# A change to a kernel

A Trainium2 kernel in raw Bass. Each change is traced through the code before it is run; then its result is given, and at the end why.

## The inputs

From the reference program:

~~~python
kernel_name = 'mk_xattn_ffn_d2_seqx_r8_8733a9'
~~~

The reference program's inputs, by name, type and shape:

~~~text
x: float32 [8, 128, 128]
ctx_1024: float32 [8, 128, 128]
L0_xattn_wqg: float32 [128]
L0_xattn_bqg: float32 [128]
L0_xattn_wkg: float32 [128]
L0_xattn_bkg: float32 [128]
L0_xattn_wvg: float32 [128]
L0_xattn_bvg: float32 [128]
L0_xattn_wql: float32 [128]
L0_xattn_bql: float32 [128]
L0_xattn_wkl: float32 [128]
L0_xattn_bkl: float32 [128]
L0_xattn_wvl: float32 [128]
L0_xattn_bvl: float32 [128]
L0_xattn_wp: float32 [128]
L0_xattn_bp: float32 [128]
L0_ffn_sim_matrix: float32 [128, 16]
L0_ffn_gates: float32 [16]
L0_ffn_q_proj: float32 [16, 128, 64]
L0_ffn_k_proj: float32 [16, 128, 64]
L0_ffn_v_proj: float32 [16, 128, 64]
L0_ffn_o_proj: float32 [16, 64, 128]
L1_xattn_Wk: float32 [128, 128]
L1_xattn_bk: float32 [128]
L1_xattn_Wq: float32 [128, 128]
L1_xattn_bq: float32 [128]
L1_xattn_Wc: float32 [128, 128]
L1_xattn_bc: float32 [128]
L1_ffn_Wg: float32 [128, 8]
L1_ffn_W1: float32 [8, 128, 176]
L1_ffn_W2: float32 [8, 128, 176]
L1_ffn_W3: float32 [8, 176, 128]
L1_ffn_Ws1: float32 [128, 352]
L1_ffn_Ws2: float32 [128, 352]
L1_ffn_Ws3: float32 [352, 128]
~~~

## The kernel

This version passes the check below. Parts that the changes do not touch are left out, as marked.

~~~python
import math
from contextlib import ExitStack
import concourse.bass as bass
from concourse import mybir
F32 = mybir.dt.float32
F32R = mybir.dt.float32r
BF16 = mybir.dt.bfloat16
I32 = mybir.dt.int32
ALU = mybir.AluOpType
ACT = mybir.ActivationFunctionType
AX = mybir.AxisListType
NB = 8
T = 128
C = 128
H0, D0 = 4, 32
E0, HD = 16, 64
H1, D1 = 16, 8
E1, HID = 8, 176
HS = 2 * HID
HALF = NB // 2
EPS = 1e-5
NEG = -1e30
RUP = HS + E1 * HID
NSHARED = -(-HS // 128)
NROUTED = E1 * HID // 128
# ... lines 26 to 42 left out
def build(nc, x_d, ctx_d, ctxT_d, cols_d, rows_d, kv_d, wattn_d, wqkv_d, wo_d, wa_d, wb_d, wdn_d, wg_d, out_d):
    starts, ends = {}, {}
    with ExitStack() as ctx:
# ... lines 46 to 57 left out
        cx = sb("cx", [T, NB, C])
# ... lines 59 to 64 left out
        kv = sb("kv", [C, 4, D0])
# ... lines 66 to 71 left out
        wg = sb("wg", [C, E1])
        ident = sb("ident", [128, 128])
        identb = sb("identb", [128, 128], BF16)
        ones = sb("ones", [128, 128])
        causal = sb("causal", [T, T])
        orderi = sb("orderi", [128, E0], I32)
        order = sb("order", [128, E0])
        wp2 = sb("wp2", [C, 1])
        part16 = sb("part16", [128, E0])
        part8 = sb("part8", [128, E1])
        hmask = sb("hmask", [128, 4])
        sel = sb("sel", [128, E0, 128], BF16)
        sel2 = sb("sel2", [128, E0 // 2, 2, HD], BF16)
        selw = sb("selw", [128, E1, HID], BF16)
# ... lines 86 to 91 left out
        xna = sb("xna", [T, NB, C])
        xnb = sb("xnb", [T, NB, C])
        xn2T = sb("xn2T", [C, NB, T])
        xn4T = xn2T[:, :, :].rearrange("p b t -> p (b t)")
        kw = sb("kw", [C, 2, 2, HALF, D0])
        kb = sb("kb", [C, 2, D0])
# ... lines 98 to 145 left out
        sc = early[:, 0:512].rearrange("p (f v i e) -> p f v i e", f=2, v=2, i=HALF)
# ... lines 147 to 149 left out
        outT = xna[:, :, :].rearrange("p b c -> p (b c)").rearrange("p (h n) -> p h n", h=2)
# ... lines 151 to 160 left out
        PB = [ctx.enter_context(nc.psum_tensor(f"bank{i}", [128, 512], F32)) for i in range(8)]
        ld_x = [sem(f"ld_x{i}") for i in range(2)]
        ld_ctx = [sem(f"ld_ctx{i}") for i in range(2)]
# ... lines 164 to 170 left out
        c_id = sem("c_id"); c_ones = sem("c_ones"); c_pool = sem("c_pool"); pool_step = sem("pool_step")
        c_part = sem("c_part"); c_sel = sem("c_sel")
# ... lines 173 to 180 left out
        k1_ready = sem("k1_ready"); sim2_ready = sem("sim2_ready"); simsum_ready = sem("simsum_ready")
        ssq_ready = sem("ssq_ready"); simr_ready = sem("simr_ready"); simn_ready = sem("simn_ready")
        egate_ready = sem("egate_ready"); vT_ready = sem("vT_ready")
        xn1_ready = sem("xn1_ready"); s_ready = sem("s_ready"); sc_ready = sem("sc_ready"); sce_ready = sem("sce_ready")
        bd_ready = sem("bd_ready"); att_ready = sem("att_ready")
        xn2_ready = sem("xn2_ready"); xn2T_ps = sem("xn2T_ps"); xn2T_ready = sem("xn2T_ready")
# ... lines 187 to 210 left out
        def head_rows(h):
            return slice(D0 * h, D0 * h + D0)
# ... lines 213 to 241 left out
        def _(sp):
# ... lines 243 to 245 left out
            sp.dma_start(cx[:, bs(0), :], ctx_d[:, bs(0), :]).then_inc(ld_ctx[0], 16)
            sp.dma_start(xr[:, bs(1), :], x_d[:, bs(1), :]).then_inc(ld_x[1], 16)
            sp.dma_start(cx[:, bs(1), :], ctx_d[:, bs(1), :]).then_inc(ld_ctx[1], 16)
# ... lines 249 to 264 left out
        def _(pool):
            steps = [0]
            def link(ins):
                steps[0] += 1
                ins.then_inc(pool_step, 1)
                pool.wait_ge(pool_step, steps[0])
            link(nc.gpsimd.memset(ident[:, :], 0.0))
            nc.gpsimd.affine_select(out=ident[:, :], in_=ident[:, :], compare_op=ALU.not_equal, fill=1.0, base=0,
                                    pattern=[[-1, 128]], channel_multiplier=1).then_inc(c_id, 1)
            nc.gpsimd.memset(m16[:, :], -0.5).then_inc(c_pool, 1)
            nc.gpsimd.iota(orderi[:, :], [[-1, E0]], base=E0, channel_multiplier=0).then_inc(c_pool, 1)
            def power(dst, src, signal):
                nc.gpsimd.tensor_tensor(dst, src, m16[:, 0:src.shape[1]], ALU.pow).then_inc(signal, 1)
            def rstd_of(n, k, b0, b1):
                pool.wait_ge(ve_ready, n)
                power(rstd[:, k, b0:b1], ve[:, k, b0:b1], rstd_ready)
            pool.wait_ge(c_pool, 2)
            rstd_of(1, 0, 0, HALF)
            rstd_of(2, 0, HALF, NB)
            nc.gpsimd.memset(ex[:, :, :], 0.0).then_inc(zeroed, 1)
            pool.wait_ge(ld_vec, 16 * 6)
            for hf in range(2):
                pool.wait_ge(xn1_ready, hf + 1)
                nc.gpsimd.tensor_tensor(xr[:, bs(hf), :], xr[:, bs(hf), :], bc(rows[:, R_BP, :], 1, HALF), ALU.add).then_inc(xbp_ready, 1)
# ... lines 289 to 301 stand in the diff
                for g in range(2):
                    ins = nc.gpsimd.memset(diag(vm[:, p, 8 * g:8 * g + 8, :], 64), 1.0)
            link(ins)
            def fill_vm(b):
                if b >= 2:
                    pool.wait_ge(pv_done, 4 * (b - 1))
                for g in range(2):
                    ins = nc.gpsimd.tensor_copy(diag(vm[:, b % 2, 8 * g:8 * g + 8, :], 0),
                                                cx[:, b, 64 * g:64 * g + 64].rearrange("p (h i) -> p h i", i=D1))
                ins.then_inc(vm_ready, 1)
            def mask_k(b):
                pool.wait_ge(ks_ready, b + 1)
                if b >= 2:
                    pool.wait_ge(s3_ready, 4 * (b - 1))
                for g in range(4):
                    ins = nc.gpsimd.tensor_tensor(km[:, b % 2, g, :, :], bc(ks[:, b, g, :].bitcast(F32), 1, 4),
                                                  bc(hmask[:, :], 2, T), ALU.mult)
                ins.then_inc(km_ready, 1)
            def add_bc(b):
                pool.wait_ge(xn3_ready, b + 1)
                nc.gpsimd.tensor_tensor(xr[:, b, :], xr[:, b, :], rows[:, R_BC, :], ALU.add).then_inc(xbc_ready, 1)
            pool.wait_ge(ld_ctx[0], 16)
            pool.wait_ge(ld_ctx[1], 16)
            pool.wait_ge(c_part, 1)
# ... lines 326 to 366 left out
        def _(act):
            for h in range(H0):
                act.dma_start(kv[head_rows(h), :, :].rearrange("p v e -> p (v e)"), kv_d[h, :].partition_broadcast(D0)).then_inc(ld_vec, 16)
# ... lines 370 to 373 left out
                nc.scalar.activation(vT[:, v, :], cxT[:, :], ACT.Identity, bias=cols[:, b:b + 1],
                                     scale=cols[:, w:w + 1]).then_inc(vT_ready, 1)
            def exp_channels(hf):
                act.wait_ge(sc_ready, hf + 1)
                nc.scalar.activation(sc2[:, hf, :, :, :], sc[:, hf, :, :, :], ACT.Exp, scale=S0_SCALE).then_inc(sce_ready, 1)
            def take_xn2T(hf):
                act.wait_ge(xn2T_ps, hf + 1)
                nc.scalar.activation(xn2T[:, bs(hf), :].rearrange("p b t -> p (b t)"), PB[6 + hf][:, :], ACT.Copy).then_inc(xn2T_ready, 1)
            def gate_exp(hf):
                act.wait_ge(gin_ready, hf + 1)
                nc.scalar.activation(gex[:, 0:HALF, :], gin[:, 0:HALF, :], ACT.Exp).then_inc(gex_ready, 1)
            def take_rwT(hf):
                act.wait_ge(rwT_ps, hf + 1)
                nc.scalar.activation(rwT[:, bs(hf), :].rearrange("p b t -> p (b t)"), PB[7 if hf else 3][:, 0:256].bitcast(BF16), ACT.Copy).then_inc(rwT_ready, 1)
            exp_channels(0)
            act.wait_ge(c_part, 1)
            nc.scalar.activation(identb[:, :], ident[:, :], ACT.Copy)
# ... lines 391 to 397 stand in the diff
            take_rwT(0)
            def take_qkv(b):
                act.wait_ge(qkv_done, 4 * b + 4)
                if b >= 2:
                    act.wait_ge(aT_ps, b - 1)
                bank = PB[0 if b % 2 == 0 else 2]
                nc.scalar.activation(qk[:, b % 2, :], bank[:, 0:2 * HD], ACT.Copy)
                nc.scalar.activation(v2[:, b % 2, :, :], bc(bank[:, 2 * HD:3 * HD], 1, 2), ACT.Copy).then_inc(qk_ready, 1)
            def take_qkT(b):
                act.wait_ge(qkT_ps, b + 1)
                if b >= 2:
                    act.wait_ge(s2_ps, b - 1)
                nc.scalar.activation(qkT[:, b % 2, :, :].rearrange("p a t -> p (a t)"), PB[1][0:HD, 0:2 * T], ACT.Copy).then_inc(qkT_ready, 1)
            def exp2(b):
                act.wait_ge(s2_ready, b + 1)
                act.wait_ge(nmx_ready, b + 1)
                if b >= 2:
# ... lines 415 to 466 left out
                nc.scalar.activation(wdhi[0:n, ch, :], wdn[0:n, ch, :], ACT.Copy).then_inc(whi_ready, 1)
            def high_hidden(k):
                n = chunk_rows(k % NCH)
                act.wait_ge(hid_ready, k + 1)
                if k >= 3:
                    act.wait_ge(down_done, k - 2)
                nc.scalar.activation(hhi[0:n, k % 3, :], hid[0:n, k % 2, :], ACT.Copy).then_inc(hhi_ready, 1)
            def router_exp(hf):
                act.wait_ge(rin_ready, hf + 1)
                nc.scalar.activation(gex[:, 0:HALF, 0:E1], gin[:, 0:HALF, 0:E1], ACT.Exp).then_inc(rex_ready, 1)
            def take_wT(hf):
                act.wait_ge(wT_ps, hf + 1)
                nc.scalar.activation(wT[:, 512 * hf:512 * hf + 512], PB[router_bank(hf)][:, 0:256].bitcast(BF16), ACT.Copy).then_inc(wT_ready, 1)
            def silu(k):
                act.wait_ge(up_ready, k + 1)
                if k >= 2:
                    b_read(act, k - 2)
# ... lines 484 to 496 stand in the diff
                        exp2(b)
                    if s == 4 * b + 8:
                        take_ks(b)
                    if s == 4 * b + 9:
                        take_pT(b)
                    if s == 4 * b + 10:
                        take_aT(b)
                    if s == 4 * b + 16:
                        take_xn3T(b)
                    if s == 4 * b + 19:
                        take_qs(b)
                if 0 <= s - Q3 - 3 < 4 * NB:
                    take_exT(s - Q3 - 3)
                if 0 <= s - Q3 < 4 * NB:
                    exp3(s - Q3)
                for hf in range(2):
# ... lines 513 to 525 left out
        def _(dve):
            steps = [0]
            def link(ins):
                steps[0] += 1
                ins.then_inc(dve_step, 1)
                dve.wait_ge(dve_step, steps[0])
            V = nc.vector
            def stats(k, b0, b1):
# ... lines 534 to 539 left out
                V.tensor_scalar(ve[:, k, b0:b1], mv[:, k, b0:b1, 1], EPS, None, ALU.add).then_inc(ve_ready, 1)
            def normalise(dst, k, b0, b1, n, signal):
                dve.wait_ge(rstd_ready, n)
                for b in range(b0, b1):
                    ins = V.tensor_scalar(dst[:, b, :], xr[:, b, :], mv[:, k, b, 0:1], rstd[:, k, b:b + 1],
                                          ALU.subtract, ALU.mult)
                ins.then_inc(signal, 1)
            def greatest(l, vi, e, n):
                link(V.tensor_reduce(gv[:, vi, 0:n], l, AX.X, ALU.max))
                link(V.tensor_tensor(ga[:, 0:n, 0:e], l, bc(gv[:, vi, 0:n], 2, e), ALU.is_equal))
            def earliest(f, vi, e, n):
                link(V.tensor_tensor(ga[:, 0:n, 0:e], ga[:, 0:n, 0:e], bc(order[:, E0 - e:E0], 1, n), ALU.mult))
                link(V.tensor_reduce(gv[:, vi, 0:n], ga[:, 0:n, 0:e], AX.X, ALU.max))
                link(V.tensor_tensor(f, ga[:, 0:n, 0:e], bc(gv[:, vi, 0:n], 2, e), ALU.is_equal))
            def two_best(e, n, step):
# ... lines 555 to 559 left out
                if step == 2:
                    link(V.scalar_tensor_tensor(out=rest, in0=a, scalar=-1e30, in1=l, op0=ALU.mult, op1=ALU.add))
                    greatest(rest, 2, e, n)
                if step == 3:
                    earliest(b, 3, e, n)
                    link(V.tensor_tensor(a, a, b, ALU.add))
            def weigh(e, n, mask):
                p = rw[:, 0:n, 0:e]
                link(V.tensor_tensor(p, gex[:, 0:n, 0:e], mask, ALU.mult))
                link(V.tensor_reduce(gv[:, 4, 0:n], p, AX.X, ALU.add))
                link(V.reciprocal(gv[:, 5, 0:n], gv[:, 4, 0:n]))
                link(V.tensor_tensor(p, p, bc(gv[:, 5, 0:n], 2, e), ALU.mult))
            def three_parts(e, n, into, b0):
                p = rw[:, 0:n, 0:e]
                for j in range(3):
                    part = into[:, b0:b0 + n, j * e:j * e + e]
                    ins = V.tensor_copy(part, p)
                    if j < 2:
                        link(ins)
                        link(V.tensor_tensor(p, p, part, ALU.subtract))
                return ins
            link(V.memset(ones[:, :], 1.0))
            c_ones_done = V.memset(wp2[:, :], 0.0)
# ... lines 583 to 598 stand in the diff
            V.tensor_scalar(rows[:, R_BQ, :], rows[:, R_BQ, :], S1_SCALE, None, ALU.mult)
            V.tensor_scalar(kb[:, 0, :], kv[:, 1, :], float(T), None, ALU.mult)
            V.tensor_scalar(kb[:, 1, :], kv[:, 3, :], float(T), None, ALU.mult)
            V.tensor_tensor(sim2[:, :], sim, sim, ALU.mult).then_inc(sim2_ready, 1)
            def key_terms(hf):
                dve.wait_ge(k1_ready, hf + 1)
                for v in range(2):
                    ins = V.tensor_tensor(kw[:, hf, v, :, :], PB[1 + 2 * hf][:, 0:HALF * D0].rearrange("p (b e) -> p b e", e=D0),
                                          bc(kv[:, 2 * v, :], 1, HALF), ALU.mult)
                ins.then_inc(k1_used, 1)
                dve.wait_ge(k1_used, hf + 1)
                for v in range(2):
                    ins = V.tensor_tensor(kw[:, hf, v, :, :], kw[:, hf, v, :, :], bc(kb[:, v, :], 1, HALF), ALU.add)
                link(ins)
                for v, q in enumerate((BQG, BQL)):
                    V.tensor_scalar(kw[:, hf, v, :, :], kw[:, hf, v, :, :], cols[:, q:q + 1], None, ALU.mult)
            def channel_scores(hf):
                dve.wait_ge(s_ready, hf + 1)
                bank = PB[2 * hf]
                qk_sum = bank[:, 0:HALF * D0].rearrange("p (b e) -> p b e", e=D0)
                q_sum = bank[:, HALF * D0:HALF * D0 + HALF]
                for v in range(2):
                    V.tensor_tensor(sc[:, hf, v, :, :], qk_sum, bc(kv[:, 2 * v, :], 1, HALF), ALU.mult)
                for v in range(2):
                    ins = V.tensor_tensor(sc2[:, hf, v, :, :], bc(q_sum, 2, D0), bc(kv[:, 2 * v + 1, :], 1, HALF), ALU.mult)
                ins.then_inc(s_used, 1)
                dve.wait_ge(s_used, hf + 1)
                link(V.tensor_tensor(sc[:, hf, :, :, :], sc[:, hf, :, :, :], sc2[:, hf, :, :, :], ALU.add))
                for v, q in enumerate((WQG, WQL)):
                    ins = V.scalar_tensor_tensor(out=sc[:, hf, v, :, :], in0=sc[:, hf, v, :, :], scalar=cols[:, q:q + 1],
                                                 in1=kw[:, hf, v, :, :], op0=ALU.mult, op1=ALU.add)
                link(ins)
                w = sc[:, hf, :, :, :].rearrange("p v i e -> p (v i) e")
                link(V.tensor_reduce(cm[:, hf, :], w, AX.X, ALU.max))
                V.tensor_tensor(w, w, bc(cm[:, hf, :], 2, D0), ALU.subtract).then_inc(sc_ready, 1)
            def channel_softmax(hf):
                w = sc[:, hf, :, :, :].rearrange("p v i e -> p (v i) e")
                e = sc2[:, hf, :, :, :].rearrange("p v i e -> p (v i) e")
                dve.wait_ge(zeroed, 1)
                dve.wait_ge(sce_ready, hf + 1)
# ... lines 639 to 644 stand in the diff
                ins.then_inc(bd_ready, 1)
            def after_channels(hf):
                dve.wait_ge(att_ready, hf + 1)
                dve.wait_ge(xbp_ready, hf + 1)
                x = xr[:, bs(hf), :].rearrange("p b c -> p (b c)")
                V.tensor_tensor(x, x, PB[4 + hf][:, :], ALU.add).then_inc(x1_ready, 1)
                dve.wait_ge(x1_ready, hf + 1)
                stats(1, HALF * hf, HALF * hf + HALF)
            def norms(hf):
                n = hn[:, bs(hf)]
                link(V.tensor_tensor(n, rstd[:, 1, bs(hf)], rstd[:, 1, bs(hf)], ALU.mult))
                link(V.scalar_tensor_tensor(out=n, in0=n, scalar=float(C), in1=mv[:, 1, bs(hf), 1], op0=ALU.mult, op1=ALU.mult))
                V.tensor_scalar(n, n, 1e-24, None, ALU.max).then_inc(hn_ready, 1)
            def gate(hf, step):
                l, g0, mark = lg[:, 0:HALF, :], gv[:, 0, 0:HALF], f1[:, 0:HALF, :]
                if step == 0:
                    dve.wait_ge(lg_ps, hf + 1)
                    dve.wait_ge(rhn_ready, hf + 1)
                    V.tensor_tensor(l, PB[5 if hf else 1][:, 0:HALF * E0].rearrange("p (b e) -> p b e", e=E0),
                                    bc(rhn[:, bs(hf)], 2, E0), ALU.mult).then_inc(lg_used, 1)
                    dve.wait_ge(lg_used, hf + 1)
                    link(V.tensor_tensor(l, l, bc(sgate[:, :], 1, HALF), ALU.subtract))
                two_best(E0, HALF, step)
                if step == 4:
                    link(V.tensor_scalar(gv[:, 1, 0:HALF], g0, 0.0, None, ALU.is_le))
                    link(V.tensor_tensor(mark, mark, bc(gv[:, 1, 0:HALF], 2, E0), ALU.mult))
                    link(V.scalar_tensor_tensor(out=f2[:, 0:HALF, :], in0=l, scalar=0.0, in1=mark, op0=ALU.is_gt, op1=ALU.max))
                    link(V.tensor_scalar(g0, g0, 0.0, None, ALU.max))
                    V.scalar_tensor_tensor(out=gin[:, 0:HALF, :], in0=l, scalar=0.0, in1=bc(g0, 2, E0),
                                           op0=ALU.max, op1=ALU.subtract).then_inc(gin_ready, 1)
                if step == 5:
                    dve.wait_ge(gex_ready, hf + 1)
                    weigh(E0, HALF, f2[:, 0:HALF, :])
                if step == 6:
                    dve.wait_ge(zeroed, 2)
# ... lines 680 to 703 stand in the diff
                b, q = i // 4, i % 4
                dve.wait_ge(rb_ready, i + 1)
                if i >= 8:
                    dve.wait_ge(qkv_done, i - 7)
                V.tensor_tensor(hm[:, b % 2, 4 * q:4 * q + 4, :], bc(xn2T[:, b, :], 1, 4),
                                PB[4 if i % 2 == 0 else 6][:, :].rearrange("p (e t) -> p e t", e=4), ALU.mult).then_inc(hm_ready, 1)
            def split(src, dst, hi, lo):
                s4 = bc(src[:, :].rearrange("p (g c) -> p g c", g=4), 2, 2)
                link(V.tensor_copy(dst[:, :, hi, :].bitcast(F32R), s4))
                return V.tensor_tensor(dst[:, :, lo, :], s4, dst[:, :, hi, :], ALU.subtract)
            def split_k(b):
                dve.wait_ge(kp_ready, b + 1)
                V.tensor_tensor(kf[:, :], PB[3][:, 0:C], rows[:, R_BK, :], ALU.add).then_inc(kp_used, 1)
                dve.wait_ge(kp_used, b + 1)
                if b >= 1:
                    dve.wait_ge(ksT_ps, b)
                split(kf, ksp, slice(0, 4, 2), slice(1, 4, 2)).then_inc(ksp_ready, 1)
            def split_q(b):
# ... lines 722 to 724 left out
                link(V.scalar_tensor_tensor(out=qf[:, :], in0=PB[query_bank(b)][:, 0:C], scalar=S1_SCALE, in1=rows[:, R_BQ, :],
                                            op0=ALU.mult, op1=ALU.add))
                split(qf, qsp, slice(0, 2), slice(2, 4)).then_inc(qsp_ready, 1)
            def softmax2_max(b):
                dve.wait_ge(s2_ps, b + 1)
                V.tensor_tensor_reduce(s2[:, b % 2, :], PB[1][:, 0:T], causal[:, :], 1.0, NEG, ALU.add, ALU.max,
# ... lines 731 to 744 left out
            def after_mixture(b):
                dve.wait_ge(o_ready, b + 1)
                V.tensor_tensor(xr[:, b, :], xr[:, b, :], PB[5][:, 0:C], ALU.add).then_inc(x2_ready, 1)
                dve.wait_ge(x2_ready, b + 1)
                stats(2, b, b + 1)
            def softmax3(u):
# ... lines 751 to 753 left out
                V.tensor_reduce(mx3[:, u % 8, :], bank, AX.X, ALU.max, negate=True).then_inc(mx3_ready, 1)
# ... lines 755 to 763 left out
            def after_attention(b):
                dve.wait_ge(c_ready, b + 1)
                dve.wait_ge(xbc_ready, b + 1)
                V.tensor_tensor(xr[:, b, :], xr[:, b, :], PB[pv_bank(b)][:, 0:C], ALU.add).then_inc(x3_ready, 1)
                dve.wait_ge(x3_ready, b + 1)
                stats(3, b, b + 1)
            def route(hf, step):
                if step == 0:
                    dve.wait_ge(rt_ps, hf + 1)
                    V.tensor_copy(lg[:, 0:HALF, 0:E1], PB[router_bank(hf)][:, 0:HALF * E1].rearrange("p (b e) -> p b e", e=E1)).then_inc(rt_used, 1)
                    dve.wait_ge(rt_used, hf + 1)
                two_best(E1, HALF, step)
                if step == 3:
                    V.tensor_tensor(gin[:, 0:HALF, 0:E1], lg[:, 0:HALF, 0:E1], bc(gv[:, 0, 0:HALF], 2, E1), ALU.subtract).then_inc(rin_ready, 1)
            def route_weights(hf, step):
                if step == 0:
                    dve.wait_ge(rex_ready, hf + 1)
                    weigh(E1, HALF, f1[:, 0:HALF, 0:E1])
                if step == 1:
                    dve.wait_ge(zeroed, 3)
                    three_parts(E1, HALF, wparts, HALF * hf).then_inc(wparts_ready, 1)
# ... lines 785 to 788 left out
                dve.wait_ge(gated_ready, k + 1)
                if k >= 2:
                    dve.wait_ge(hlo_ready, k - 1)
                if not is_routed(k):
                    V.tensor_tensor(hid[0:n, k % 2, :], gated[0:n, k % 2, :], bank, ALU.mult).then_inc(hid_ready, 1)
                    return
                V.tensor_tensor(hid[:, k % 2, :], gated[:, k % 2, :], bank, ALU.mult).then_inc(prod_ready, 1)
                dve.wait_ge(prod_ready, n_routed(k))
                V.tensor_tensor(hid[:, k % 2, :], hid[:, k % 2, :], PB[3 if n_routed(k) % 2 == 1 else 4][:, :], ALU.mult).then_inc(hid_ready, 1)
            def low_down(ch):
                n = chunk_rows(ch)
                dve.wait_ge(whi_ready, ch + 1)
                V.tensor_tensor(wdlo[0:n, ch, :], wdn[0:n, ch, :], wdhi[0:n, ch, :].bitcast(F32), ALU.subtract).then_inc(wdlo_ready, 1)
            def result(hf):
                dve.wait_ge(down_done, NCH * (hf + 1))
                V.tensor_copy(outT[:, hf, :], PB[5 if hf else 6][:, :]).then_inc(out_ready, 1)
            scale_hidden(0)
# ... lines 806 to 813 stand in the diff
                    if s == 4 * b + 8:
                        softmax2_norm(b)
                    if s == 4 * b + 11:
                        mix(b, 0)
                    if s == 4 * b + 12:
                        mix(b, 1)
                    if s == 4 * b + 14:
                        after_mixture(b)
                    if s == 4 * b + 15:
                        normalise(xna, 2, b, b + 1, 5 + b, xn3_ready)
                    if s == 4 * b + 18:
                        split_q(b)
                    if s == 4 * b + 4:
                        split_k(b)
                if s + 2 < 4 * NB:
                    scale_hidden(s + 2)
                if 0 <= s - Q3 < 4 * NB:
                    softmax3(s - Q3)
                for b in range(NB):
                    if s == Q3 + 4 * b + 8:
                        divide(b)
                    if s == Q3 + 4 * b + 11:
                        after_attention(b)
                    if s == Q3 + 4 * b + 13:
                        normalise(xnb, 3, b, b + 1, 5 + NB + b, xn4_ready)
                for hf in range(2):
                    if 0 <= s - tail(hf) - 1 < 4:
                        route(hf, s - tail(hf) - 1)
                    if 0 <= s - tail(hf) - 6 < 2:
                        route_weights(hf, s - tail(hf) - 6)
                if 0 <= s - F4 + 2 < NCH:
                    low_down(s - F4 + 2)
                if 0 <= s - F4 < 2 * NCH:
                    hidden(s - F4)
                if s - F4 in (NCH + 3, 2 * NCH + 3):
                    result(0 if s - F4 == NCH + 3 else 1)
        @block.tensor
        def _(pe):
# ... lines 852 to 860 stand in the diff
                        r = head_rows(h)
# ... lines 862 to 875 stand in the diff
                    b = HALF * hf + i
                    for v in range(2):
                        last = mm(PB[4 + hf][:, C * i:C * i + C], vT[:, v, T * b:T * b + T], bd[:, hf, v, i, :],
                                  start=(v == 0), stop=(v == 1))
                last.then_inc(att_ready, 1)
            def turn_x2(hf):
                if hf == 1:
                    pe.wait_ge(ssq_ready, 1)
                pe.wait_ge(xn2_ready, hf + 1)
                for i in range(HALF):
                    last = tr(PB[6 + hf][:, T * i:T * i + T], xnb[:, HALF * hf + i, :], ident[:, :])
                last.then_inc(xn2T_ps, 1)
            def gate_logits(hf):
                pe.wait_ge(x1_ready, 2) if hf else pe.wait_ge(k1_used, 1)
                pe.wait_ge(xn2T_ready, hf + 1)
                for i in range(HALF):
                    last = mm(PB[5 if hf else 1][:, E0 * i:E0 * i + E0], xn2T[:, HALF * hf + i, :], simn[:, :], start=True, stop=True)
                last.then_inc(lg_ps, 1)
            def turn_rw(hf):
                pe.wait_ge(xn2T_ready, 2) if hf else pe.wait_ge(k1_used, 2)
                pe.wait_ge(parts_ready, hf + 1)
                for i in range(HALF):
                    last = tr(PB[7 if hf else 3][:, 0:256].bitcast(BF16)[:, T * i:T * i + T], parts[:, HALF * hf + i, :], identb[:, :])
# ... lines 899 to 910 stand in the diff
                b, q = i // 4, i % 4
                pe.wait_ge(rwT_ready, b // HALF + 1)
                if i == 0:
                    pe.wait_ge(x1_ready, 1)
                if i == 1:
                    pe.wait_ge(xn2T_ready, 1)
                if i >= 2:
                    pe.wait_ge(hm_ready, i - 1)
                for e in range(4):
                    last = mm(PB[4 if i % 2 == 0 else 6][:, T * e:T * e + T], sel[:, 4 * q + e, :], rwT[:, b, :],
                              start=True, stop=True)
                last.then_inc(rb_ready, 1)
            def project(i):
                b, q = i // 4, i % 4
                bank = PB[0 if b % 2 == 0 else 2]
                pe.wait_ge(hm_ready, i + 1)
                if i == 0:
# ... lines 928 to 933 left out
                for e in range(4 * q, 4 * q + 4):
                    last = mm(bank[:, 0:3 * HD], hm[:, b % 2, e, :], wqkv[:, e, :], start=(e == 0), stop=(e == E0 - 1))
                last.then_inc(qkv_done, 1)
            def turn_qk(b):
                pe.wait_ge(ks_ready, b) if b >= 1 else pe.wait_ge(lg_used, 1)
                pe.wait_ge(qk_ready, b + 1)
                tr(PB[1][0:HD, 0:T], qk[:, b % 2, 0:HD], ident[:, :])
                tr(PB[1][0:HD, T:2 * T], qk[:, b % 2, HD:2 * HD], ident[:, :]).then_inc(qkT_ps, 1)
            def scores2(b):
                pe.wait_ge(qkT_ready, b + 1)
                mm(PB[1][:, 0:T], qkT[:, b % 2, 0, :], qkT[:, b % 2, 1, :], start=True, stop=True).then_inc(s2_ps, 1)
            def turn_p(b):
                pe.wait_ge(kp_used, b + 2) if b + 1 < NB else pe.wait_ge(aT_ready, b)
                pe.wait_ge(pn_ready, b + 1)
                tr(PB[3][:, 0:T], pn[:, b % 2, :], ident[:, :]).then_inc(pT2_ps, 1)
            def attend2(b):
                pe.wait_ge(pT2_ready, b + 1)
                mm(PB[3][:, 0:T], v2[:, b % 2, :, :].rearrange("p j d -> p (j d)"), pT2[:, b % 2, :], start=True, stop=True).then_inc(aT_ps, 1)
            def project_k(b):
# ... lines 953 to 959 left out
                mm(PB[3][:, 0:C], cxT[:, T * b:T * b + T], wattn[:, 0, :], start=True, stop=True).then_inc(kp_ready, 1)
            def turn_k(b):
                pe.wait_ge(s2_ready, b + 1)
                pe.wait_ge(ksp_ready, b + 1)
                for g in range(4):
                    last = tr(PB[1][:, T * g:T * g + T], ksp[:, g, :, :].rearrange("p a c -> p (a c)"), ident[:, :])
                last.then_inc(ksT_ps, 1)
            def spread_pairs(b, i):
# ... lines 968 to 972 left out
                for r in range(4):
                    last = mm(PB[5][:, T * r:T * r + T], sel2[:, 4 * i + r, :, :].rearrange("p j d -> p (j d)"), rwT[:, b, :],
                              start=True, stop=True)
                last.then_inc(mixw_ready, 1)
            def project_o(b):
# ... lines 978 to 980 left out
                for r in range(E0 // 2):
                    last = mm(PB[5][:, 0:C], mixT[:, r, :], wo[:, r, :], start=(r == 0), stop=(r == E0 // 2 - 1))
                last.then_inc(o_ready, 1)
            def turn_x3(b):
# ... lines 985 to 991 left out
                tr(PB[query_bank(b)][:, 0:T], xna[:, b, :], ident[:, :]).then_inc(xn3T_ps, 1)
            def project_q(b):
                pe.wait_ge(xn3T_ready, b + 1)
                mm(PB[query_bank(b)][:, 0:C], xn3T[:, :], wattn[:, 1, :], start=True, stop=True).then_inc(qp_ready, 1)
            def turn_q(b):
                pe.wait_ge(qsp_ready, b + 1)
                for g in range(4):
                    last = tr(PB[query_bank(b)][:, T * g:T * g + T], qsp[:, g, :, :].rearrange("p a c -> p (a c)"), ident[:, :])
                last.then_inc(qsT_ps, 1)
            def scores3(u):
# ... lines 1002 to 1011 left out
                mm(PB[bank][:, :], qs[:, b, g, :], km[:, b % 2, g, :, :].rearrange("p j k -> p (j k)"),
                   start=True, stop=True).then_inc(s3_ready, 1)
            def turn_ex(v):
# ... lines 1015 to 1021 left out
                for j in range(4):
                    last = tr(PB[1 if v % 2 == 0 else 3][:, T * j:T * j + T], ex[:, v % 4, T * j:T * j + T], ident[:, :])
                last.then_inc(exT_ps, 1)
            def attend3(w):
# ... lines 1026 to 1035 left out
                for j in range(4):
                    h = 4 * g + j
                    last = mm(PB[pv_bank(b)][:, T * (g // 2):T * (g // 2) + T], vm[:, b % 2, h, :], exT[:, w % 4, T * j:T * j + T],
                              start=(h % 8 == 0), stop=(h % 8 == 7))
                last.then_inc(pv_done, 1)
            def project_c(b):
                pe.wait_ge(yT_ready, b + 1)
                mm(PB[pv_bank(b)][:, 0:C], yT[:, b % 2, :], wattn[:, 2, :], start=True, stop=True).then_inc(c_ready, 1)
            def turn_x4(hf):
                pe.wait_ge(x3_ready, NB) if hf else pe.wait_ge(qs_ready, NB)
                pe.wait_ge(xn4_ready, HALF * hf + HALF)
                for i in range(HALF):
                    last = tr(PB[router_bank(hf)][:, T * i:T * i + T], xnb[:, HALF * hf + i, :], ident[:, :])
                last.then_inc(xn4T_ps, 1)
            def router(hf):
# ... lines 1051 to 1053 left out
                for i in range(HALF):
                    b = HALF * hf + i
                    last = mm(PB[router_bank(hf)][:, E1 * i:E1 * i + E1], xn4T[:, T * b:T * b + T], wg[:, :], start=True, stop=True)
# ... lines 1057 to 1063 left out
            def up(k):
# ... lines 1065 to 1068 left out
                def three(bank, hi, lo):
                    for j, (w, x) in enumerate(((hi, x4hi), (hi, x4lo), (lo, x4hi))):
                        last = mm(bank[0:n, :], w[:, c0:c0 + n], x[:, cols4], start=(j == 0), stop=(j == 2))
# ... lines 1072 to 1084 left out
                if is_routed(k):
# ... lines 1086 to 1091 left out
                    last = mm(PB[3 if r % 2 == 1 else 4][:, :], selw[:, :, :].rearrange("p e j -> p (e j)")[:, c0 - HS:c0 - HS + 128],
                              wT[:, 512 * hf:512 * hf + 512], start=True, stop=True)
                last.then_inc(up_ready, 1)
            def down(k):
                hf, ch = k // NCH, k % NCH
                n = chunk_rows(ch)
                bank = PB[5 if hf else 6]
                pe.wait_ge(hlo_ready, k + 1)
                if ch == 0:
                    pe.wait_ge(wT_ready, hf + 1)
                if hf == 0:
                    pe.wait_ge(wdlo_ready, ch + 1)
                for j, (w, h) in enumerate(((wdhi, hhi), (wdhi, hlo), (wdlo, hhi))):
                    last = mm(bank[:, :], w[0:n, ch, :], h[0:n, k % 3, :], start=(ch == 0 and j == 0), stop=(ch == NCH - 1 and j == 2))
                last.then_inc(down_done, 1)
                if ch == 0:
                    pe.wait_ge(x3_ready, HALF * (hf + 1))
                    for i in range(HALF):
                        mm(bank[:, T * i:T * i + T], xr[:, HALF * hf + i, :], ident[:, :], start=False, stop=False)
# ... lines 1111 to 1117 stand in the diff
                        turn_qk(b)
                    if s == 4 * b + 6:
                        scores2(b)
                    if s == 4 * b + 8:
                        turn_k(b)
                    if s == 4 * b + 9:
                        turn_p(b)
                    if s == 4 * b + 10:
                        attend2(b)
                    if s == 4 * b + 11:
                        spread_pairs(b, 0)
                    if s == 4 * b + 12:
                        spread_pairs(b, 1)
                    if s == 4 * b + 13:
                        project_o(b)
                    if s == 4 * b + 16:
                        turn_x3(b)
# ... lines 1135 to 1164 left out
def kernel(**inputs):
# ... lines 1166 to 1172 left out
    laid = {
# ... lines 1174 to 1178 left out
        "kv": kvecs.reshape(4, H0, D0).transpose(1, 0, 2).reshape(H0, 4 * D0),
# ... lines 1180 to 1182 left out
        "wa": np.concatenate([a[fb + "Ws1"], a[fb + "W1"].transpose(1, 0, 2).reshape(C, E1 * HID)], axis=1),
        "wb": np.concatenate([a[fb + "Ws2"], a[fb + "W2"].transpose(1, 0, 2).reshape(C, E1 * HID)], axis=1),
        "wdn": np.concatenate([a[fb + "Ws3"], a[fb + "W3"].reshape(E1 * HID, C)], axis=0),
# ... lines 1186 to 1197 left out
~~~

## The check

Each version is built for the chip and then run in the instruction-level simulator with its race detector on. The run must end, and the outputs must be finite and agree with the reference within bounds. A version can fail by a data race, a semaphore race, a deadlock, NaN or inf, wrong values, a read of memory that it has not written, or a refusal by the build. The simulator fills memory that was never written with NaN and refuses most reads of bytes that still belong to an earlier tile.

## Change 1, to the kernel above

~~~diff
--- before.py
+++ after.py
@@ -289,13 +289,13 @@
             pool.wait_ge(ssq_ready, 1)
             power(sim2[:, :], sim2[:, :], simr_ready)
             nc.gpsimd.memset(parts[:, :, :], 0.0).then_inc(zeroed, 1)
+            link(nc.gpsimd.memset(causal[:, :], 0.0))
+            nc.gpsimd.affine_select(out=causal[:, :], in_=causal[:, :], compare_op=ALU.is_ge, fill=NEG, base=0,
+                                    pattern=[[-1, T]], channel_multiplier=1).then_inc(c_pool, 1)
             for hf in range(2):
                 rstd_of(3 + hf, 1, HALF * hf, HALF * hf + HALF)
                 pool.wait_ge(hn_ready, hf + 1)
                 power(rhn[:, bs(hf)], hn[:, bs(hf)], rhn_ready)
-            link(nc.gpsimd.memset(causal[:, :], 0.0))
-            nc.gpsimd.affine_select(out=causal[:, :], in_=causal[:, :], compare_op=ALU.is_ge, fill=NEG, base=0,
-                                    pattern=[[-1, T]], channel_multiplier=1).then_inc(c_pool, 1)
             nc.gpsimd.memset(wparts[:, :, :], 0.0).then_inc(zeroed, 1)
             link(nc.gpsimd.memset(vm[:, :, :, :], 0.0))
             for p in range(2):
@@ -391,7 +391,6 @@
             exp_channels(1)
             nc.scalar.activation(sel[:, :, :], bc(part16[:, :], 2, 128), ACT.Copy).then_inc(c_sel, 1)
             take_xn2T(0)
-            take_xn2T(1)
             nc.scalar.activation(sel2[:, :, :, :].rearrange("p r j d -> p (r j) d"), bc(part16[:, :], 2, HD), ACT.Copy)
             nc.scalar.activation(selw[:, :, :], bc(part8[:, :], 2, HID), ACT.Copy).then_inc(c_sel, 1)
             gate_exp(0)
@@ -484,13 +483,15 @@
                 n = chunk_rows(k % NCH)
                 nc.scalar.activation(gated[0:n, k % 2, :], PB[0 if k % 2 == 0 else 2][0:n, :], ACT.Silu).then_inc(gated_ready, 1)
             for s in range(LAST):
+                if s == 2:
+                    take_xn2T(1)
+                if s == 9:
+                    gate_exp(1)
+                if s == 12:
+                    take_rwT(1)
                 for b in range(NB):
                     if s == 4 * b + 4:
                         take_qkv(b)
-                    if b == 0 and s == 6:
-                        gate_exp(1)
-                    if b == 0 and s == 9:
-                        take_rwT(1)
                     if s == 4 * b + 5:
                         take_qkT(b)
                     if s == 4 * b + 7:
@@ -583,16 +584,11 @@
             c_ones_done.then_inc(c_ones, 1)
             dve.wait_ge(ld_x[0], 16)
             stats(0, 0, HALF)
+            dve.wait_ge(c_pool, 2)
+            V.tensor_copy(order[:, :], orderi[:, :])
+            normalise(xna, 0, 0, HALF, 1, xn1_ready)
             dve.wait_ge(ld_x[1], 16)
             stats(0, HALF, NB)
-            dve.wait_ge(c_id, 1)
-            V.tensor_reduce(part16[:, :], ident[:, 0:3 * E0].rearrange("p (m e) -> p e m", m=3), AX.X, ALU.add)
-            V.tensor_reduce(part8[:, :], ident[:, 0:3 * E1].rearrange("p (m e) -> p e m", m=3), AX.X, ALU.add)
-            V.tensor_reduce(hmask[:, :], ident[:, :].rearrange("p (g j i) -> p j g i", g=4, j=4), AX.XY, ALU.add).then_inc(c_part, 1)
-            normalise(xna, 0, 0, HALF, 1, xn1_ready)
-            normalise(xna, 0, HALF, NB, 2, xn1_ready)
-            dve.wait_ge(c_pool, 2)
-            V.tensor_copy(order[:, :], orderi[:, :])
             dve.wait_ge(ld_vec, 16 * 6)
             dve.wait_ge(c_ones, 1)
             V.tensor_scalar(wp2[:, :], cols[:, WP:WP + 1], 2.0, None, ALU.mult)
@@ -639,6 +635,8 @@
                 link(V.tensor_reduce(cs[:, hf, :], e, AX.X, ALU.add))
                 link(V.reciprocal(cs[:, hf, :], cs[:, hf, :]))
                 link(V.scalar_tensor_tensor(out=w, in0=e, scalar=wp2[:, 0:1], in1=bc(cs[:, hf, :], 2, D0), op0=ALU.mult, op1=ALU.mult))
+            def turn_heads(hf):
+                w = sc[:, hf, :, :, :].rearrange("p v i e -> p (v i) e")
                 for h in range(H0):
                     r = head_rows(h)
                     ins = V.transpose(bd[r, hf, :, :, r].rearrange("p v i e -> p (v i) e"), w[r, :, :])
@@ -680,24 +678,28 @@
                     three_parts(E0, HALF, parts, HALF * hf).then_inc(parts_ready, 1)
             dve.wait_ge(sim2_ready, 1)
             key_terms(0)
+            dve.wait_ge(c_id, 1)
+            V.tensor_reduce(part16[:, :], ident[:, 0:3 * E0].rearrange("p (m e) -> p e m", m=3), AX.X, ALU.add)
+            V.tensor_reduce(part8[:, :], ident[:, 0:3 * E1].rearrange("p (m e) -> p e m", m=3), AX.X, ALU.add)
+            V.tensor_reduce(hmask[:, :], ident[:, :].rearrange("p (g j i) -> p j g i", g=4, j=4), AX.XY, ALU.add).then_inc(c_part, 1)
             channel_scores(0)
-            key_terms(1)
+            normalise(xna, 0, HALF, NB, 2, xn1_ready)
+            channel_softmax(0)
+            turn_heads(0)
             dve.wait_ge(simsum_ready, 1)
             V.tensor_scalar(sim2[:, :], PB[7][:, 0:E0], 1e-24, None, ALU.max).then_inc(ssq_ready, 1)
-            channel_softmax(0)
+            key_terms(1)
             channel_scores(1)
             dve.wait_ge(egate_ready, 1)
             link(V.tensor_scalar(sgate[:, :], sgate[:, :], 1.0, None, ALU.add))
             V.reciprocal(sgate[:, :], sgate[:, :])
             after_channels(0)
             channel_softmax(1)
+            normalise(xnb, 1, 0, HALF, 3, xn2_ready)
+            norms(0)
             dve.wait_ge(simr_ready, 1)
             V.tensor_tensor(simn[:, :], sim, sim2[:, :], ALU.mult).then_inc(simn_ready, 1)
-            normalise(xnb, 1, 0, HALF, 3, xn2_ready)
-            norms(0)
-            after_channels(1)
-            normalise(xnb, 1, HALF, NB, 4, xn2_ready)
-            norms(1)
+            turn_heads(1)
             for step in range(7):
                 gate(0, step)
             def scale_hidden(i):
@@ -806,8 +808,15 @@
             scale_hidden(1)
             dve.wait_ge(c_pool, 3)
             for s in range(LAST):
-                if s in (1, 2, 3, 4, 5, 7, 8):
-                    gate(1, (1, 2, 3, 4, 5, 7, 8).index(s))
+                if s == 0:
+                    after_channels(1)
+                if s == 1:
+                    normalise(xnb, 1, HALF, NB, 4, xn2_ready)
+                    norms(1)
+                if 4 <= s < 9:
+                    gate(1, s - 4)
+                if 10 <= s < 12:
+                    gate(1, s - 5)
                 for b in range(NB):
                     if s == 4 * b + 7:
                         softmax2_max(b)
@@ -852,9 +861,16 @@
             mm = nc.tensor.matmul
             tr = nc.tensor.transpose
             pe.wait_ge(c_ones, 1)
-            for hf in range(2):
+            def sum_keys(hf):
+                pe.wait_ge(ld_ctx[hf], 16)
+                for i in range(HALF):
+                    b = HALF * hf + i
+                    for h in range(H0):
+                        r = head_rows(h)
+                        last = mm(PB[1 + 2 * hf][r, D0 * i:D0 * i + D0], ones[:, 0:D0], cx[:, b, r], start=True, stop=True)
+                last.then_inc(k1_ready, 1)
+            def sum_queries(hf):
                 pe.wait_ge(xn1_ready, hf + 1)
-                pe.wait_ge(ld_ctx[hf], 16)
                 for i in range(HALF):
                     b = HALF * hf + i
                     for h in range(H0):
@@ -862,14 +878,12 @@
                         mm(PB[2 * hf][r, D0 * i:D0 * i + D0], xna[:, b, r], cx[:, b, r], start=True, stop=True)
                         last = mm(PB[2 * hf][r, HALF * D0 + i:HALF * D0 + i + 1], xna[:, b, r], ones[:, 0:1], start=True, stop=True)
                 last.then_inc(s_ready, 1)
-                for i in range(HALF):
-                    b = HALF * hf + i
-                    for h in range(H0):
-                        r = head_rows(h)
-                        last = mm(PB[1 + 2 * hf][r, D0 * i:D0 * i + D0], ones[:, 0:D0], cx[:, b, r], start=True, stop=True)
-                last.then_inc(k1_ready, 1)
+            sum_keys(0)
+            sum_queries(0)
+            sum_keys(1)
             pe.wait_ge(sim2_ready, 1)
             mm(PB[7][:, 0:E0], ones[:, :], sim2[:, :], start=True, stop=True).then_inc(simsum_ready, 1)
+            sum_queries(1)
             def attend_channels(hf):
                 pe.wait_ge(bd_ready, hf + 1)
                 for i in range(HALF):
@@ -899,12 +913,10 @@
                 last.then_inc(rwT_ps, 1)
             pe.wait_ge(vT_ready, 2)
             attend_channels(0)
-            attend_channels(1)
             turn_x2(0)
             pe.wait_ge(simn_ready, 1)
             gate_logits(0)
-            turn_x2(1)
-            gate_logits(1)
+            attend_channels(1)
             pe.wait_ge(c_sel, 1)
             turn_rw(0)
             def spread(i):
@@ -1111,7 +1123,11 @@
             spread(0)
             spread(1)
             for s in range(LAST):
-                if s == 9:
+                if s == 2:
+                    turn_x2(1)
+                if s == 3:
+                    gate_logits(1)
+                if s == 12:
                     turn_rw(1)
                 for b in range(NB):
                     if s == 4 * b + 5:
~~~

### Trace

1. Hunks, in order.
 - Pool: the `causal` memset and select (`pool_step`, third `c_pool`) move ahead of the `rstd_of(3 + hf...)` loop.
 - ACT prologue: `take_xn2T(1)` leaves (PB[7], `xn2T`).
 - ACT loop: `take_xn2T(1)` at s=2, `gate_exp(1)` at 9, `take_rwT(1)` at 12.
 - DVE start: `order` copy and first `normalise` precede the second `stats`; `part16/part8/hmask` and second `normalise` leave.
 - DVE: `turn_heads` is split from `channel_softmax` (`sc`, `bd`, `bd_ready`).
 - DVE middle: reordered; `after_channels(1)`, `norms(1)` leave.
 - DVE loop: `after_channels(1)` at s=0, normalise/norms at 1, gate(1) steps 0-4 at 4..8, steps 5-6 at 10, 11.
 - PE: `sum_keys`/`sum_queries` split, PB[0..3]; `attend_channels(1)` after `gate_logits(0)`; `turn_x2(1)` at s=2, `gate_logits(1)` at 3, `turn_rw(1)` at 12.

2. Pool against the pre-loop `dve.wait_ge(c_pool, 3)`. DVE reaches it before s=0, and `norms(1)` now runs at s=1. Does Pool need `hn_ready` 2 first? No: the third `c_pool` increment now stands after `parts` and before `rstd_of(3,...)`. It requires only `ssq_ready` 1 and `xn1_ready` 2. The linked memset still precedes the select, so `pool_step` numbers stay sequential. `wait c_pool 2` can only be met by m16 and iota, since Pool itself waits for 2 before going on. The parts memset (`zeroed` 2) still precedes, so gate(0) step 6 is served.

3. DVE start. `stats(0,0,4)` gives `ve_ready` 1; Pool returns `rstd_ready` 1; `normalise(...,1,...)` waits 1 and raises `xn1_ready` to 1. Pool may then add BP to `xr` blocks 0..3 while DVE's second `stats` reads blocks 4..7: disjoint. `ve_ready` 2 follows, `rstd_ready` 2. The second normalise waits 2 and raises `xn1_ready` to 2 before Pool touches blocks 4..7. `orderi` is covered by `c_pool` 2; many linked DVE operations separate the `order` write from `earliest`.

4. Selectors. `ident` is read after `wait c_id 1`. ACT's `exp_channels(0)` needs `sc_ready` 1, then `c_part` 1: DVE issues c_part before `channel_scores(0)`, which waits only on PE. `identb`, `sel` and `selw` sit after that wait.

5. PE and DVE prologue, cycle test. PE: `sum_keys(0)` needs `ones` (c_ones 1, waited) and `ld_ctx[0]`; k1_ready 1. DVE `key_terms(0)` proceeds. `sum_queries(0)` needs xn1_ready 1, given; s_ready 1. `channel_scores(0)` proceeds. `sum_keys(1)`: k1_ready 2. `sim2_ready` 1 is already raised by DVE; simsum into PB[7]. `sum_queries(1)` waits xn1_ready 2, raised after channel_scores(0), which needs only s_ready 1. `channel_softmax(0)` needs zeroed 1 (raised before Pool's ld_vec wait) and sce_ready 1. Then simsum_ready, key_terms(1), channel_scores(1) with s_ready 2. No cycle.
 The `kw` multiplies in key_terms are unlinked, but `channel_scores` has a `link` on a later DVE instruction before it reads `kw`.

6. `turn_heads`. `sc` is written under `link`, so the transposes read completed data. For hf=1 the instructions between are normalise to `xnb`, norms to `hn`, and `simn`; none names `sc` or `bd`. The `zeroed` 1 wait precedes both calls.

7. Middle chain. PE `attend_channels(0)` (bd_ready 1) gives att_ready 1. DVE `after_channels(0)` gives x1_ready 1, ve_ready 3; xbp_ready 1 came from Pool. Pool: rstd_ready 3, then hn_ready 1 from `norms(0)`, then rhn. PE `turn_x2(0)` gets xn2_ready 1; ACT `take_xn2T(0)` follows exp_channels(1) and sel. `simn` needs simr_ready 1, which Pool issued before rstd_of(3). `gate_logits(0)` uses PB[1] after k1_used 1. `attend_channels(1)` waits bd_ready 2, raised by turn_heads(1) right after simn. DVE gate(0) then needs lg_ps 1 and rhn_ready 1, both reachable.

8. Does anything in gate(0) overwrite operands of the later `attend_channels(1)`? Formerly gate(0) came after att_ready 2; now `lg`, `ga`, `gin`, `gex` and `xn2T` block 0..3 may be written while PE reads `vT` and `bd`. `xn2T` is its own allocation. The placement of `vT`, `bd` and the gate scratch is in left-out lines; nothing printed shows an overlap. `parts` and `ex` were already cleared earlier. `rwT` and `hm` writes follow rwT_ps / rb_ready, after attend_channels(1) in PE order; the Trainium skill states matmuls complete in program order.

9. Banks. PB[5]: attend(1), read by after_channels(1) at s=0; `gate_logits(1)` waits x1_ready 2, then writes. gate(1) step 0 reads at DVE s=4. `spread_pairs(0,0)` at s=11 follows turn_p(0), which waits pn_ready 1; that comes from DVE s=8, after s=4. PB[7]: simsum, read before ssq_ready; `turn_x2(1)` waits that; ACT reads at 2; `turn_rw(1)` waits xn2T_ready 2. PB[4]: `spread(0)` waits x1_ready 1. PB[6]: `spread(1)` waits xn2T_ready 1. By bank, as the Trainium skill's PSUM page asks, each handover is guarded. The waits of `turn_x3` are left out.

10. Loop, first trips. DVE s=0: att_ready 2 and xbp_ready 2 exist; x1_ready 2, ve_ready 4; `scale_hidden(2)` waits rb_ready 3, for which spread(2) needs hm_ready 1, given before the loop. DVE s=1: rstd_ready 4 from Pool, xn2_ready 2, hn_ready 2; Pool goes on to rhn_ready 2. PE s=2: turn_x2(1), ssq_ready held. ACT s=2: xn2T_ready 2. PE s=3: lg_ps 2. DVE s=4: step 0 waits both lg_ps 2 and rhn_ready 2. `scale_hidden(5)` at s=3 only needs spread(5), whose hm_ready 4 is from DVE s=1+1 at the latest.

11. That last trip needs a correction: hm_ready 4 is scale_hidden(3), issued at s=1. It is earlier still, so step 10 holds.

12. Loop, middle. DVE s=8: step 4, gin_ready 2, before softmax2_norm(0). ACT s=9: gate_exp(1), gex_ready 2. DVE s=10: 10-5=5, s=11: 6, parts_ready 2 before mix(0,0). PE s=12 turn_rw(1), ACT s=12 take_rwT(1). All seven steps run once. First user of the second half of `rwT` is spread(16), issued two ahead around s=14, waiting rwT_ready 2: after both s=12 calls on PE and ACT. ACT's s=9 wait sits behind take_ks(0) at s=8, which needs only DVE s=4 and s=7. `hm` block 4 reads `xn2T[:,4]` at i=16, after rb_ready 17 and hence rwT_ready 2.

13. Scratch. gate(1) reuses `lg`, `gv`, `ga` after gate(0) finished; `gex` is rewritten after gin_ready 2, past gate(0)'s weigh. Pool's `wparts` and `vm` memsets stay behind hn_ready 2, thus behind att_ready 2. Semaphore counts keep their one-producer order: ve_ready 4 at s=0 still precedes 5 at s=14.

14. Weighing: no cycle, no unordered access among printed lines. The riskiest new access is PE reading `vT`/`bd` for half 1 while gate(0) runs; the printed names are separate, with layout unseen. The riskiest new wait is `c_pool` 3, closed by the moved select. The forecast is a pass.

Verdict before the run: it passes the check (chance of passing: 86 in 100).

### Result

The version passed the check.

## Why change 1 passed

A near version deadlocked:

~~~text
DeadlockException: Deadlock detected!
simulate(): machine quiescent with 20 timeline(s) still parked — deadlock:
  core 0 I-106: parked on SemWait { wait: SyncWait { sync_type: semaphore, id: 119, ant_name: Some("ve_ready"), wait_mode: sem_ge_imm, wait_value: Some(4), wait_reg: None }, receive_overhead_ns: 35 }
  core 0 I-1306: parked on SemWait { wait: SyncWait { sync_type: semaphore, id: 113, ant_name: Some("c_pool"), wait_mode: sem_ge_imm, wait_value: Some(3), wait_reg: None }, receive_overhead_ns: 11 }
[cut]
~~~

From that version to this one:

~~~diff
--- before.py
+++ after.py
@@ -290,11 +290,11 @@
             power(sim2[:, :], sim2[:, :], simr_ready)
             nc.gpsimd.memset(parts[:, :, :], 0.0).then_inc(zeroed, 1)
+            link(nc.gpsimd.memset(causal[:, :], 0.0))
+            nc.gpsimd.affine_select(out=causal[:, :], in_=causal[:, :], compare_op=ALU.is_ge, fill=NEG, base=0,
+                                    pattern=[[-1, T]], channel_multiplier=1).then_inc(c_pool, 1)
             for hf in range(2):
                 rstd_of(3 + hf, 1, HALF * hf, HALF * hf + HALF)
                 pool.wait_ge(hn_ready, hf + 1)
                 power(rhn[:, bs(hf)], hn[:, bs(hf)], rhn_ready)
-            link(nc.gpsimd.memset(causal[:, :], 0.0))
-            nc.gpsimd.affine_select(out=causal[:, :], in_=causal[:, :], compare_op=ALU.is_ge, fill=NEG, base=0,
-                                    pattern=[[-1, T]], channel_multiplier=1).then_inc(c_pool, 1)
             nc.gpsimd.memset(wparts[:, :, :], 0.0).then_inc(zeroed, 1)
             link(nc.gpsimd.memset(vm[:, :, :, :], 0.0))
~~~

The change moves `after_channels(1)` and `norms(1)` into the DVE loop, behind `dve.wait_ge(c_pool, 3)`. Pool's loop needs both: `rstd_of(3 + hf, ...)` with hf=1 waits `ve_ready` 4, which `stats(1, ...)` inside `after_channels(1)` raises, and then `hn_ready` 2, which `norms(1)` raises.

With the causal select after that loop, as in the near version, Pool waits for `ve_ready` 4 while DVE waits for the third `c_pool`, which only that select gives. The part of the message that is printed shows those two waits, of 20 parked timelines: I-106 on `ve_ready` 4 and I-1306 on `c_pool` 3. It names no engines, but the code puts the first on Pool and the second on DVE.

The passing version issues `link(nc.gpsimd.memset(causal[:, :], 0.0))` and the select with `.then_inc(c_pool, 1)` ahead of the loop. The select then depends on nothing DVE raises after its wait. The kernel before the change kept the select late safely, because `after_channels(1)` and `norms(1)` stood before the DVE wait.

The deciding rule comes from the code and the message: each engine's block runs in program order, so an increment must not stand behind a wait that needs something past its own waiter. The simulator pass does not settle a chip run; the chip was not run.

The trace in hindsight. The forecast was right. Step 2 decided it, with step 10 confirming `ve_ready` 4 at s=0.

Step 2 is false in "It requires only `ssq_ready` 1 and `xn1_ready` 2": Pool also waits `ld_vec` 96, and `ve_ready` 1 and 2.

Step 3 is false in "Pool may then add BP to `xr` blocks 0..3 while DVE's second `stats` reads blocks 4..7": `rstd_of(2, 0, HALF, NB)` stands before the add, so Pool first waits `ve_ready` 2, raised by that second `stats`.

Step 8 is false where it says that `xn2T` block 0..3 may be written while PE reads `vT` and `bd`: `take_xn2T(0)` writes it after `turn_x2(0)`, which follows `attend_channels(0)`, and `gate_logits(0)` waits `xn2T_ready` 1 ahead of `attend_channels(1)`.

Step 10's hm_ready timing was corrected by step 11 to s=1.

Step 8 (layout of `vT`, `bd`, gate scratch), step 9 (`pn_ready`, `turn_x3`) and step 12 (`take_ks`, place of `spread`) rested on left-out lines. The pass settles these doubts for the simulated run only.

To carry over. When work that raises a semaphore is moved behind a wait on its engine, check that the engine giving the awaited increment does not first wait for that moved work.
